# A change to a kernel

A Trainium2 kernel in raw Bass. Each change is traced through the code before it is run; then its result is given, and at the end why.

## The inputs

From the reference program:

~~~python
kernel_name = 'mk_lm_tower_d1_tok_ids1024_r4_f59bf0'
~~~

The reference program's inputs, by name, type and shape:

~~~text
x: int32 [16, 128]
L0_tok_base_weight: float32 [256, 8000]
L0_tok_lora_A: float32 [8000, 16]
L0_tok_lora_B: float32 [16, 256]
L0_attn_Wq: float32 [256, 256]
L0_attn_Wk: float32 [256, 256]
L0_attn_Wv: float32 [256, 512]
L0_attn_Wg: float32 [256, 512]
L0_attn_gk_w1: float32 [256, 16]
L0_attn_gk_w2: float32 [16, 256]
L0_attn_gk_b2: float32 [256]
L0_attn_g_norm_w: float32 [128]
L0_attn_Wo: float32 [512, 256]
L0_ffn_w1: float32 [8, 256, 704]
L0_ffn_w3: float32 [8, 256, 704]
L0_ffn_w2: float32 [8, 704, 256]
~~~

## The kernel

This version passes the check below. Parts that the changes do not touch are left out, as marked.

~~~python
import concourse.bass as bass
from concourse import mybir
from contextlib import ExitStack
B, S, D = 16, 128, 256
VOCAB, RANK = 8000, 16
H, DV, CHUNK = 4, 128, 64
DK = D // H
NV = H * DV
GATE_NORM, EPS = 16.0, 1e-5
E, F = 8, 704
P = 128
KT = D // P
TW = D + RANK
NP = B // 2
PT = 2 * S
FC = -(-F // P)
FT = F - (FC - 1) * P
POS = S // E
ET = B * POS
WCOLS = RANK + 2 * D + 2 * NV
WQK = RANK + 2 * D
C13 = KT * 2 * P
T13 = KT * 2 * FT
W13 = (FC - 1) * C13 + T13
RAW = W13 + FC * D
TABLE_LN_EXP, TABLE_SILU = 6, 18
def need(eng, sem, count):
    if isinstance(count, int) and count <= 0:
        return
    eng.wait_ge(sem, count)
def wait_apart(eng, sem, count, passed):
    need(eng, sem, count)
    eng.sem_inc(passed, 1)
def least(count, top):
    return min(count, top) if isinstance(count, int) else count
def layer_kernel(nc, ids, table, w_attn, w_o, lora_b, w2_bias, g_norm, w13, w2_main, w2_tail,
                 scratch, out):
    f32, f32r, i32 = mybir.dt.float32, mybir.dt.float32r, mybir.dt.int32
    ALU, ACT, AX = mybir.AluOpType, mybir.ActivationFunctionType, mybir.AxisListType
    ctx = ExitStack()
    with ctx:
        def sb(name, shape, dt=f32):
            return ctx.enter_context(nc.sbuf_tensor(name, shape, dt))
        def sem(name):
            return ctx.enter_context(nc.semaphore(name))
# ... lines 46 to 63 left out
        G = sb("G", [P, 2, TW])
        Hres = sb("Hres", [P, B, D])
# ... lines 66 to 69 left out
        stats2 = sb("stats2", [P, 2, 6])
        mv2 = sb("mv2", [P, 2, 2])
# ... lines 72 to 74 left out
        x_hi = sb("x_hi", [P, KT, PT], f32r)
        x_lo = sb("x_lo", [P, KT, PT], f32r)
# ... lines 77 to 79 left out
        sg = sb("sg", [P, 2, NV])
# ... lines 81 to 102 left out
        bank = [ctx.enter_context(nc.psum_tensor(f"bank{n}", [P, 512], f32)) for n in range(8)]
        q_ps, k_ps = bank[0], bank[1]
        xt_ps, xt2_ps = bank[3], bank[2]
# ... lines 106 to 111 left out
        g_ps = [bank[7], bank[6]]
# ... lines 113 to 122 left out
        xt_done, xhi_done, xlo_done = sem("xt_done"), sem("xhi_done"), sem("xlo_done")
# ... lines 124 to 127 left out
        v_done, v_copied, g_done, silu_done = sem("v_done"), sem("v_copied"), sem("g_done"), sem("silu_done")
# ... lines 129 to 131 left out
        wo_done, h2_done, h2_stored = sem("wo_done"), sem("h2_done"), sem("h2_stored")
        bn2_done, mv2_done, veps2_done, rstd2_done, xn2_done = (
            sem("bn2_done"), sem("mv2_done"), sem("veps2_done"), sem("rstd2_done"), sem("xn2_done"))
        xt2_done, x2hi_done, x2lo_done = sem("xt2_done"), sem("x2hi_done"), sem("x2lo_done")
        raw_in = [sem(f"raw_in{s}") for s in range(2)]
# ... lines 137 to 142 left out
        stored = [sem(f"stored{s}") for s in range(2)]
        dve_passed, pool_passed = sem("dve_passed"), sem("pool_passed")
        block = ctx.enter_context(nc.Block())
        def steps(eng, step):
            for i in (-1, 0, 1):
                step(i)
            with eng.Fori(2, NP - 1) as i:
                step(i)
            for i in (NP - 1, NP, NP + 1):
                step(i)
        def on(j):
            return not isinstance(j, int) or 0 <= j < NP
        def experts(eng, expert):
            expert(0, 0)
            expert(1, 1)
            with eng.Fori(1, E // 2) as pair:
                for s in range(2):
                    expert(pair * 2 + s, s)
        def chunk13(c):
            return (c * C13, C13 if c < FC - 1 else T13)
        def chunk2(c):
            return (W13 + c * D, D)
        def rows2(c):
            return P if c < FC - 1 else FT
        def first_chunk(i):
            return not isinstance(i, int) or 0 <= i - 2 < FC
        def first13(c):
            a, n = chunk13(c) if isinstance(c, int) else (c * C13, C13)
            return slice(a, a + n) if isinstance(c, int) else bass.ds(a, n)
        def first2(c):
            rows = slice(0, rows2(c) if isinstance(c, int) else P)
            return rows, slice(W13 + c * D, W13 + (c + 1) * D) if isinstance(c, int) else bass.ds(c * D + W13, D)
        def raw_count(e, s):
            return (e // 2 + 1) * 48 if isinstance(e, int) else (e - s) * 24 + 48
        def x2_view(x2, j):
            return x2[:, :].rearrange("p (e kt i j) -> p kt e i j", e=E, kt=2 * KT, i=POS)[:, :, :, :, bass.ds(j, 1)].rearrange(
                "p kt e i j -> p kt e (i j)")
        def xt2_src():
            return xt2_ps[:, :].rearrange("p (kt e i) -> p kt e i", kt=2 * KT, e=E)
        @block.sync
        def _(sp):
            sp.dma_start(ids_raw[:, :], ids).then_inc(ids_in, 16)
            wa_raw = raw[1][:, 0:KT * WCOLS].rearrange("p (k n) -> p k n", k=KT)
            wa_dram = w_attn.rearrange("(k p) n -> p k n", p=P)
            sp.dma_start(wa_raw[:, :, 0:WQK], wa_dram[:, :, 0:WQK]).then_inc(wa_in, 16)
            sp.dma_start(loraB_sb[:, :], lora_b).then_inc(gates_in, 16)
            sp.dma_start(w2b_sb[:, :], w2_bias).then_inc(gates_in, 16)
            sp.dma_start(gn_sb[:, :], g_norm).then_inc(gn_in, 16)
            for t in range(2):
                sp.wait_ge(gathered[t], 16)
            sp.dma_start(wa_raw[:, :, WQK:WCOLS], wa_dram[:, :, WQK:WCOLS]).then_inc(wa_rest_in, 16)
            sp.dma_start(raw[1][:, KT * WCOLS:KT * WCOLS + H * D].rearrange("p (h n) -> p h n", h=H),
                         w_o.rearrange("(h p) n -> p h n", p=P)).then_inc(wo_in, 16)
            def load_expert(e, s):
                sp.dma_start(raw[s][:, 0:W13], w13[e, :, :]).then_inc(raw_in[s], 16)
                sp.dma_start(raw[s][:, W13:W13 + (FC - 1) * D], w2_main[e, :, :]).then_inc(raw_in[s], 16)
                sp.dma_start(raw[s][0:FT, W13 + (FC - 1) * D:RAW], w2_tail[e, :, :]).then_inc(raw_in[s], 16)
# ... lines 200 to 202 left out
            def store_h2(j):
                sp.wait_ge(h2_done, j + 1)
                sp.dma_start(scratch[:, :, bass.ds(j, 1), :].rearrange("t p j d -> p t (j d)"),
                             Hres[:, bass.ds(j * 2, 2), :]).then_inc(h2_stored, 16)
            with sp.Fori(0, NP) as j:
                store_h2(j)
            sp.wait_ge(h2_stored, 16 * NP)
            def load_residual(e, s):
                sp.dma_start(h_res[:, s, :].rearrange("p (t d) -> p t d", t=2),
                             scratch[:, bass.ds(e * POS, POS), :, :].rearrange("t i j d -> (i j) t d")
                             ).then_inc(res_in[s], 16)
            def store_out(e, s):
                sp.wait_ge(y_done, e + 1)
                sp.dma_start(out[e, :, :] if isinstance(e, int) else
                             out[bass.ds(e, 1), :, :].rearrange("e p n -> p (e n)"),
                             y_out[:, s, :]).then_inc(stored[s], 16)
            sp.wait_ge(x2lo_done, NP)
            load_residual(0, 0)
            load_residual(1, 1)
            def expert(e, s, last=False):
                if not last:
                    sp.wait_ge(w13_lo_done, (e + 1) * FC)
                    sp.wait_ge(w2_lo_done, (e + 1) * FC)
                    if isinstance(e, int):
                        load_expert(e + 2, s)
                    else:
                        sp.dma_start(raw[s][:, 0:W13], w13[bass.ds(e + 2, 1), :, :].rearrange("e p n -> p (e n)")).then_inc(raw_in[s], 16)
                        sp.dma_start(raw[s][:, W13:W13 + (FC - 1) * D], w2_main[bass.ds(e + 2, 1), :, :].rearrange("e p n -> p (e n)")).then_inc(raw_in[s], 16)
                        sp.dma_start(raw[s][0:FT, W13 + (FC - 1) * D:RAW], w2_tail[bass.ds(e + 2, 1), :, :].rearrange("e p n -> p (e n)")).then_inc(raw_in[s], 16)
                store_out(e, s)
                if not last:
                    load_residual(e + 2, s)
# ... lines 235 to 242 left out
        def _(pool):
            def select(n, tile, op, fill, base, step, channel):
                pool.wait_ge(consts, n)
                nc.gpsimd.affine_select(out=tile, in_=tile, compare_op=op, fill=fill, base=base,
                                        pattern=[[step, P]], channel_multiplier=channel).then_inc(consts, 1)
# ... lines 248 to 253 left out
            def gather(j):
                if on(j):
                    for t in range(2):
                        need(pool, gathered[t], 16 * j)
                    nc.gpsimd.tensor_copy(ids_now[:, :], ids_ok[:, bass.ds(j * 2, 2)]).then_inc(ids_sel, 1)
                    need(pool, h_done, j)
                    need(pool, lt_done, j)
                    wait_apart(pool, ids_sel, j + 1, pool_passed)
                    for t in range(2):
                        nc.gpsimd.indirect_dma_start(
                            G[:, t, :], None, table,
                            bass.IndirectOffsetOnAxis(ap=ids_now[:, t:t + 1], axis=0)).then_inc(gathered[t], 16)
            def split_first(c):
                cols = first13(c)
                pool.wait_ge(w13_hi_done, c + 1)
                nc.gpsimd.tensor_tensor(e_lo[:, cols], raw[0][:, cols],
                                        e_hi[:, cols].bitcast(f32), ALU.subtract).then_inc(w13_lo_done, 1)
            def step(i):
                if on(i - 2):
                    j = i - 2
                    need(pool, rstd2_done, j)
                    wait_apart(pool, mv2_done, j + 1, pool_passed)
                    nc.gpsimd.tensor_scalar(veps2[:, :], mv2[:, :, 1], 1.0, EPS, ALU.mult, ALU.add).then_inc(veps2_done, 1)
                    pool.wait_ge(veps2_done, j + 1)
                    need(pool, xn2_done, j)
                    nc.gpsimd.tensor_tensor(rstd2[:, :], veps2[:, :], minus_half[:, 0:2], ALU.pow).then_inc(rstd2_done, 1)
                if on(i + 1):
                    j = i + 1
                    need(pool, rstd_done, j)
                    wait_apart(pool, mv_done, j + 1, pool_passed)
                    nc.gpsimd.tensor_scalar(veps[:, :], mv[:, :, 1], 1.0, EPS, ALU.mult, ALU.add).then_inc(veps_done, 1)
                    pool.wait_ge(veps_done, j + 1)
                    need(pool, xn_done, j)
                    nc.gpsimd.tensor_tensor(rstd[:, :], veps[:, :], minus_half[:, 0:2], ALU.pow).then_inc(rstd_done, 1)
                    if not on(i - 1):
                        gather(j + 1)
                if on(i - 1):
                    j = i - 1
                    for t in range(2):
                        need(pool, rr_done, 2 * j + t - 1)
                        wait_apart(pool, ss_done, 2 * j + t + 1, pool_passed)
                        nc.gpsimd.tensor_scalar(ms[:, t, :], ss[:, t, :], 1.0 / DV, EPS, ALU.mult, ALU.add).then_inc(ms_done, 1)
                        pool.wait_ge(ms_done, 2 * j + t + 1)
                        need(pool, og_done, 2 * j + t - 1)
                        nc.gpsimd.tensor_tensor(rr[:, t, :], ms[:, t, :], minus_half[:, 0:H], ALU.pow).then_inc(rr_done, 1)
                        if t == 0 and on(i + 1):
                            gather(i + 2)
                if first_chunk(i):
                    split_first(i - 2)
            gather(0)
            for i in (-1, 0, 1):
                step(i)
            with pool.Fori(2, NP - 2) as i:
                step(i)
            for i in (NP - 2, NP - 1, NP, NP + 1):
                step(i)
            def expert(e, s):
                for c in range(FC):
                    a, n = chunk13(c)
                    pool.wait_ge(w13_hi_done, (e + 1) * FC + c + 1)
                    nc.gpsimd.tensor_tensor(e_lo[:, a:a + n], raw[1 - s][:, a:a + n],
                                            e_hi[:, a:a + n].bitcast(f32), ALU.subtract).then_inc(w13_lo_done, 1)
            with pool.Fori(0, E // 2 - 1) as pair:
                for s in range(2):
                    expert(pair * 2 + s, s)
            expert(E - 2, 0)
        @block.scalar
        def _(act):
            def copy(dst, src):
                return nc.scalar.activation(dst, src, ACT.Copy)
            def table_set(n):
                act.add_instruction(mybir.InstLoadActFuncSet(
                    name=nc.get_next_instruction_name(), engine=mybir.EngineType.Activation, act_func_set_id=n))
            table_set(TABLE_LN_EXP)
            wa_raw = raw[1][:, 0:KT * WCOLS].rearrange("p (k n) -> p k n", k=KT)
            act.wait_ge(wa_in, 16)
            copy(wa_hi[:, :, 0:WQK], wa_raw[:, :, 0:WQK]).then_inc(wa_hi_done, 1)
            def step(i):
                en, fw, bk, cc = i + 1, i, i - 1, i - 2
                if on(fw):
                    j = fw
                    act.wait_ge(xt_done, j + 1)
                    need(act, v_done, 2 * j)
                    copy(x_hi[:, :, :].rearrange("p k n -> p (k n)"), xt_ps[:, :]).then_inc(xhi_done, 1)
                if isinstance(i, int) and i == 0:
                    act.wait_ge(wa_rest_in, 16)
                    copy(wa_hi[:, :, WQK:], wa_raw[:, :, WQK:]).then_inc(wa_hi_done, 1)
                if on(fw):
                    j = fw
# ... lines 343 to 351 left out
                if first_chunk(i):
                    c = i - 2
                    act.wait_ge(raw_in[0], 48)
                    copy(e_hi[:, first13(c)], raw[0][:, first13(c)]).then_inc(w13_hi_done, 1)
                    rows, cols = first2(c)
                    copy(e_hi[rows, cols], raw[0][rows, cols]).then_inc(w2_hi_done, 1)
                def square(t):
                    j = bk
                    act.wait_ge(pv_done, 2 * j + t + 1)
                    need(act, ss_done, 2 * j + t)
                    nc.scalar.activation(sq[:, :], o_ps[t][:, :], ACT.Square).then_inc(sq_done, 1)
                def o_high(t):
                    j = bk
                    act.wait_ge(ot_done, 2 * j + t + 1)
                    need(act, wo_done, j)
                    copy(o_hi[:, t, :, :].rearrange("p h n -> p (h n)"), o_ps[t][:, :]).then_inc(ohi_done, 1)
                def v_copy(t):
                    j = fw
                    act.wait_ge(v_done, 2 * j + t + 1)
                    need(act, pv_done, 2 * j + t - 1)
                    copy(v_sb[:, t, :], v_ps[:, :]).then_inc(v_copied, 1)
                def silu(t):
                    j = fw
                    act.wait_ge(g_done, 2 * j + t + 1)
                    need(act, og_done, 2 * j + t - 1)
                    nc.scalar.activation(sg[:, t, :], g_ps[t][:, :], ACT.Silu).then_inc(silu_done, 1)
                if on(bk):
                    square(0)
                if on(cc):
                    j = cc
                    act.wait_ge(xt2_done, j + 1)
                    copy(x2_view(x2_hi, j), xt2_src()).then_inc(x2hi_done, 1)
                if on(fw):
                    j = fw
                    act.wait_ge(z_done, j + 1)
                    need(act, gk_done, j)
                    nc.scalar.activation(lsig[:, :], z_ps[:, :], ACT.Abs).then_inc(abs_done, 1)
                    act.wait_ge(abs_done, j + 1)
                    nc.scalar.activation(lsig[:, :], lsig[:, :], ACT.Exp, scale=-1.0).then_inc(exp_done, 1)
                    act.wait_ge(exp_done, j + 1)
                    nc.scalar.activation(lsig[:, :], lsig[:, :], ACT.Ln, bias=1.0).then_inc(ln_done, 1)
                if on(bk):
                    square(1)
                if on(fw):
                    v_copy(0)
                if on(bk):
                    o_high(0)
                if on(fw):
                    j = fw
                    act.wait_ge(cum_done, j + 1)
                    need(act, qg_done, j)
                    nc.scalar.activation(e_pos[:, :, :].rearrange("p k n -> p (k n)"), cum_ps[:, :], ACT.Exp).then_inc(epos_done, 1)
                    need(act, kg_done, j)
                    nc.scalar.activation(e_neg[:, :, :].rearrange("p k n -> p (k n)"), cum_ps[:, :], ACT.Exp, scale=-1.0).then_inc(eneg_done, 1)
                    table_set(TABLE_SILU)
                    silu(0)
                    v_copy(1)
                    silu(1)
                if on(bk):
                    o_high(1)
                if on(fw):
                    table_set(TABLE_LN_EXP)
            for i in (-1, 0, 1):
                step(i)
            with act.Fori(2, NP - 1) as i:
                step(i)
            for i in (NP - 1, NP, NP + 1):
                step(i)
            table_set(TABLE_SILU)
            def w13_high(e, s, c):
                a, n = chunk13(c)
                if c == 0:
                    act.wait_ge(raw_in[1 - s], raw_count(e + 1, 1 - s))
                act.wait_ge(up_done, e * FC + c + 1)
                copy(e_hi[:, a:a + n], raw[1 - s][:, a:a + n]).then_inc(w13_hi_done, 1)
            def w2_high(e, s, c):
                a, n = chunk2(c)
                act.wait_ge(down_done, e * FC + c + 1)
                copy(e_hi[0:rows2(c), a:a + n], raw[1 - s][0:rows2(c), a:a + n]).then_inc(w2_hi_done, 1)
            def expert(e, s, before=True, after=True):
                for c in range(FC):
                    n = e * FC + c
                    r = rows2(c)
                    act.wait_ge(up_done, n + 1)
                    need(act, mul_done, n - 2)
                    w = c % 3 * ET
                    nc.scalar.activation(s_act[0:r, w:w + ET], gu_ps[c % 3][0:r, 0:ET], ACT.Silu).then_inc(act_done, 1)
                    if after:
                        w13_high(e, s, c)
                    if c >= 2 and after:
                        w2_high(e, s, c - 2)
                    if c < 2 and before:
                        w2_high(e - 1, 1 - s, FC - 2 + c)
# ... lines 445 to 452 left out
        def _(dve):
# ... lines 454 to 461 left out
            dve.wait_ge(ids_done, 1)
            nc.vector.tensor_tensor(ids_f[:, :], ids_raw[:, :], ids_f[:, :], ALU.add).then_inc(ids_done, 1)
            dve.wait_ge(ids_done, 2)
            nc.vector.tensor_scalar(ids_ok[:, :], ids_f[:, :], 0.0, float(VOCAB - 1), ALU.max, ALU.min).then_inc(ids_done, 1)
            wa_raw = raw[1][:, 0:KT * WCOLS].rearrange("p (k n) -> p k n", k=KT)
            wo_raw = raw[1][:, KT * WCOLS:KT * WCOLS + H * D]
            wo_hi2 = wo_hi[:, :, :].rearrange("p h n -> p (h n)")
            wo_lo2 = wo_lo[:, :, :].rearrange("p h n -> p (h n)")
            wo_scaled, wo_hi_done = sem("wo_scaled"), sem("wo_hi_done")
            def wa_low(part, cols):
                dve.wait_ge(wa_hi_done, part)
                nc.vector.tensor_tensor(wa_lo[:, :, cols], wa_raw[:, :, cols],
                                        wa_hi[:, :, cols].bitcast(f32), ALU.subtract).then_inc(wa_lo_done, 1)
            wa_low(1, slice(0, WQK))
            def norm(src, j, stats, mv, bn_done, mv_done, rstd_done, xn_done):
                for t in range(2):
                    last = nc.vector.bn_stats(stats[:, t, :], src[:, bass.ds(2 * j + t, 1), :].rearrange("p o d -> p (o d)"))
                last.then_inc(bn_done, 1)
                need(dve, rstd_done, j)
                need(dve, xn_done, j)
                wait_apart(dve, bn_done, j + 1, dve_passed)
                for t in range(2):
                    last = nc.vector.bn_aggr(mv[:, t, :], stats[:, t, :])
                last.then_inc(mv_done, 1)
            def normed(dst, src, j, mv, rstd, xn_done):
                for t in range(2):
                    last = nc.vector.tensor_scalar(
                        dst[:, t, :], src[:, bass.ds(2 * j + t, 1), :].rearrange("p o d -> p (o d)"),
                        mv[:, t, 0:1], rstd[:, t:t + 1], ALU.subtract, ALU.mult)
                last.then_inc(xn_done, 1)
            def step(i):
                en, fw, bk, cc = i + 1, i, i - 1, i - 2
                if on(fw):
                    dve.wait_ge(xhi_done, fw + 1)
                    nc.vector.tensor_tensor(x_lo[:, :, :].rearrange("p k n -> p (k n)"), xt_ps[:, :],
                                            x_hi[:, :, :].rearrange("p k n -> p (k n)").bitcast(f32),
                                            ALU.subtract).then_inc(xlo_done, 1)
                if isinstance(i, int) and i == 0:
                    wa_low(2, slice(WQK, WCOLS))
                if on(cc):
                    j = cc
                    dve.wait_ge(wo_done, j + 1)
                    rows = Hres[:, bass.ds(2 * j, 2), :]
                    nc.vector.tensor_tensor(rows, rows, wo_ps[:, :].rearrange("p (t d) -> p t d", t=2), ALU.add).then_inc(h2_done, 1)
                    need(dve, mv2_done, j)
                    wait_apart(dve, h2_done, j + 1, dve_passed)
                    norm(Hres, j, stats2, mv2, bn2_done, mv2_done, rstd2_done, xn2_done)
                if on(bk):
                    j = bk
                    dve.wait_ge(a_done, j + 1)
                    dve.wait_ge(consts, 9)
                    need(dve, pv_done, 2 * j)
                    for r in range(2):
                        nc.vector.tensor_tensor(
                            am[:, r, :, :, :].rearrange("p a b t -> p (a b) t"),
                            a_ps[r][:, :].rearrange("p (n t) -> p n t", t=P),
                            mask[:, :].unsqueeze(1).broadcast_to([P, 4, P]), ALU.mult).then_inc(am_done, 1)
                if on(cc):
                    j = cc
                    dve.wait_ge(rstd2_done, j + 1)
                    need(dve, xt2_done, j)
                    normed(xn2, Hres, j, mv2, rstd2, xn2_done)
                if on(en):
                    j = en
                    dve.wait_ge(lora_done, j + 1)
                    for t in range(2):
                        dve.wait_ge(gathered[t], 16 * j + 16)
                    nc.vector.tensor_tensor(Hres[:, bass.ds(2 * j, 2), :], G[:, :, 0:D],
                                            lora_ps[:, :].rearrange("p (t d) -> p t d", t=2), ALU.add).then_inc(h_done, 1)
                    need(dve, mv_done, j)
                    wait_apart(dve, h_done, j + 1, dve_passed)
                    norm(Hres, j, stats, mv, bn_done, mv_done, rstd_done, xn_done)
                def sums(t):
                    j = bk
                    dve.wait_ge(sq_done, 2 * j + t + 1)
                    need(dve, ms_done, 2 * j + t - 1)
                    nc.vector.tensor_reduce(ss[:, t, :], sq[:, :].rearrange("p (h n) -> p h n", h=H), AX.X,
                                            ALU.add).then_inc(ss_done, 1)
                def gated(t):
                    j = bk
                    dve.wait_ge(rr_done, 2 * j + t + 1)
                    dve.wait_ge(silu_done, 2 * j + t + 1)
                    need(dve, ot_done, 2 * j + t - 1)
                    for h in range(H):
                        cols = slice(h * DV, (h + 1) * DV)
                        last = nc.vector.scalar_tensor_tensor(og[:, t, cols], o_ps[t][:, cols], rr[:, t, h:h + 1],
                                                              sg[:, t, cols], ALU.mult, ALU.mult)
                    last.then_inc(og_done, 1)
                def o_low(t):
                    j = bk
                    dve.wait_ge(ohi_done, 2 * j + t + 1)
                    nc.vector.tensor_tensor(o_lo[:, t, :, :].rearrange("p h n -> p (h n)"), o_ps[t][:, :],
                                            o_hi[:, t, :, :].rearrange("p h n -> p (h n)").bitcast(f32),
                                            ALU.subtract).then_inc(olo_done, 1)
                if on(cc):
                    j = cc
                    dve.wait_ge(x2hi_done, j + 1)
                    nc.vector.tensor_tensor(x2_view(x2_lo, j), xt2_src(), x2_view(x2_hi, j).bitcast(f32),
                                            ALU.subtract).then_inc(x2lo_done, 1)
                if on(bk):
                    sums(0)
                if on(fw):
# ... lines 564 to 566 left out
                    nc.vector.scalar_tensor_tensor(gk[:, :, :].rearrange("p a b -> p (a b)"), z_ps[:, :], 0.0,
                                                   lsig[:, :], ALU.min, ALU.subtract).then_inc(gk_done, 1)
                if first_chunk(i):
                    c = i - 2
                    rows, cols = first2(c)
                    dve.wait_ge(w2_hi_done, c + 1)
                    nc.vector.tensor_tensor(e_lo[rows, cols], raw[0][rows, cols], e_hi[rows, cols].bitcast(f32),
                                            ALU.subtract).then_inc(w2_lo_done, 1)
                if on(en):
                    j = en
# ... lines 577 to 597 left out
                if isinstance(i, int) and i == 0:
# ... lines 599 to 603 left out
                    dve.wait_ge(wo_hi_done, 1)
                    nc.vector.tensor_tensor(wo_lo2, wo_raw, wo_hi2.bitcast(f32), ALU.subtract).then_inc(wa_lo_done, 1)
            for i in (-1, 0, 1):
                step(i)
# ... lines 608 to 611 left out
            def w2_low(e, s, c):
                a, n = chunk2(c)
                r = rows2(c)
                dve.wait_ge(w2_hi_done, (e + 1) * FC + c + 1)
                nc.vector.tensor_tensor(e_lo[0:r, a:a + n], raw[1 - s][0:r, a:a + n],
                                        e_hi[0:r, a:a + n].bitcast(f32), ALU.subtract).then_inc(w2_lo_done, 1)
            def result(e, s):
                dve.wait_ge(down_done, (e + 1) * FC)
                dve.wait_ge(res_in[s], (e // 2 + 1) * 16 if isinstance(e, int) else (e - s) * 8 + 16)
                need(dve, stored[s], (e // 2) * 16 if isinstance(e, int) else (e - s) * 8)
                for t in range(2):
                    last = nc.vector.tensor_tensor(y_out[:, s, t * D:(t + 1) * D], y_ps[t][:, 0:D],
                                                   h_res[:, s, t * D:(t + 1) * D], ALU.add)
                last.then_inc(y_done, 1)
            def expert(e, s, before=True, after=True):
                for c in range(FC):
                    n = e * FC + c
                    r = rows2(c)
                    w = c % 3 * ET
                    if c == 1 and before:
                        result(e - 1, 1 - s)
                    dve.wait_ge(act_done, n + 1)
                    need(dve, hlo_done, n - 2)
                    up = gu_ps[c % 3][:, ET:2 * ET] if r == P else gu_ps[c % 3][FT:2 * FT, 0:ET]
                    nc.vector.tensor_tensor(h32[0:r, w:w + ET], s_act[0:r, w:w + ET], up, ALU.mult).then_inc(mul_done, 1)
                    dve.wait_ge(mul_done, n + 1)
                    need(dve, down_done, n - 2)
                    nc.vector.tensor_copy(h_hi[0:r, w:w + ET], h32[0:r, w:w + ET]).then_inc(hhi_done, 1)
                    dve.wait_ge(hhi_done, n + 1)
                    nc.vector.tensor_tensor(h_lo[0:r, w:w + ET], h32[0:r, w:w + ET],
                                            h_hi[0:r, w:w + ET].bitcast(f32), ALU.subtract).then_inc(hlo_done, 1)
                    if c >= 2 and after:
                        w2_low(e, s, c - 2)
                    if c < 2 and before:
                        w2_low(e - 1, 1 - s, FC - 2 + c)
# ... lines 647 to 655 left out
        def _(pe):
            mm = nc.tensor.matmul
            def split_mm(out, w_pairs, x_pairs):
                n = len(w_pairs)
                for k, ((wh, wl), (xh, xl)) in enumerate(zip(w_pairs, x_pairs)):
                    mm(out, wh, xh, start=k == 0, stop=False)
                    mm(out, wh, xl, start=False, stop=False)
                    last = mm(out, wl, xh, start=False, stop=k == n - 1)
                return last
            COL_Q, COL_K, COL_G, COL_V = RANK, RANK + D, RANK + 2 * D, RANK + 2 * D + NV
            def weights(c0, n):
                return [(wa_hi[:, k, c0:c0 + n], wa_lo[:, k, c0:c0 + n]) for k in range(KT)]
            def tokens(c0, n):
                return [(x_hi[:, k, c0:c0 + n], x_lo[:, k, c0:c0 + n]) for k in range(KT)]
            pe.wait_ge(consts, 9)
            pe.wait_ge(gates_in, 32)
            def step(i):
                en, fw, bk, cc = i + 1, i, i - 1, i - 2
                if on(fw):
                    j = fw
                    pe.wait_ge(xn_done, j + 1)
                    need(pe, olo_done, 2 * j - 3)
                    for t in range(2):
                        for k in range(KT):
                            last = nc.tensor.transpose(xt_ps[:, k * PT + t * S:k * PT + (t + 1) * S],
                                                       xn[:, t, k * P:(k + 1) * P], ident[:, :])
                    last.then_inc(xt_done, 1)
                def output_projection(t):
                    j = cc
                    if isinstance(j, int) and j == 0:
                        pe.wait_ge(wa_lo_done, 3)
                    need(pe, silu_done, least(2 * j + 3, 2 * NP))
                    pe.wait_ge(olo_done, 2 * j + t + 1)
                    return split_mm(wo_ps[:, t * D:(t + 1) * D],
                                    [(o_hi[:, t, h, :], o_lo[:, t, h, :]) for h in range(H)],
                                    [(wo_hi[:, h, :], wo_lo[:, h, :]) for h in range(H)])
                def lora_transpose():
                    j = en
                    for t in range(2):
                        pe.wait_ge(gathered[t], 16 * j + 16)
                    need(pe, xg_copied, j)
                    for t in range(2):
                        last = nc.tensor.transpose(small_ps[0:RANK, t * S:(t + 1) * S], G[:, t, D:TW], ident[:, :])
                    last.then_inc(lt_done, 1)
                def lora():
                    j = en
                    pe.wait_ge(lt_copied, j + 1)
                    need(pe, h2_done, j - 2)
                    for t in range(2):
                        last = mm(lora_ps[:, t * D:(t + 1) * D], loraT[:, t * S:(t + 1) * S], loraB_sb[:, :],
                                  start=True, stop=True)
                    last.then_inc(lora_done, 1)
                if on(cc):
                    output_projection(0)
                if on(bk):
                    j = bk
                    pe.wait_ge(kg_done, j + 1)
                    pe.wait_ge(v_copied, 2 * j + 2)
                    for t in range(2):
                        for m in range(2):
                            for r in range(2):
                                rows = slice(r * DK, (r + 1) * DK)
                                cols = slice((t * 2 + m) * P, (t * 2 + m + 1) * P)
                                last = mm(a_ps[r][:, cols], kg[rows, m, t * S:(t + 1) * S],
                                          qg[rows, m, t * S:(t + 1) * S], start=True, stop=True)
                    last.then_inc(a_done, 1)
                if on(cc):
                    output_projection(1).then_inc(wo_done, 1)
                if on(fw):
                    j = fw
                    pe.wait_ge(xlo_done, j + 1)
                    if isinstance(j, int) and j == 0:
                        pe.wait_ge(wa_lo_done, 1)
                    need(pe, silu_done, 2 * j)
                    split_mm(small_ps[0:RANK, PT:2 * PT], weights(0, RANK), tokens(0, PT)).then_inc(xg_done, 1)
                if on(fw):
                    j = fw
                    need(pe, qg_done, j)
                    for m in range(KT):
                        last = split_mm(q_ps[:, m * PT:(m + 1) * PT], weights(COL_Q + m * P, P), tokens(0, PT))
                    last.then_inc(q_done, 1)
                if on(en):
                    lora_transpose()
                if on(fw):
                    j = fw
                    need(pe, kg_done, j)
                    for m in range(KT):
                        last = split_mm(k_ps[:, m * PT:(m + 1) * PT], weights(COL_K + m * P, P), tokens(0, PT))
                    last.then_inc(k_done, 1)
                if on(en):
                    lora()
                def values(t):
                    j = bk
                    pe.wait_ge(am_done, 2 * j + 2)
                    if t == 0:
                        need(pe, xlo_done, least(j + 2, NP))
                        need(pe, olo_done, 2 * j - 1)
                    else:
                        need(pe, x2lo_done, j)
                        need(pe, olo_done, 2 * j)
                    for h in range(H):
                        last = mm(o_ps[t][:, h * DV:(h + 1) * DV], am[:, h % 2, t, h // 2, :],
                                  v_sb[:, t, h * DV:(h + 1) * DV], start=True, stop=True)
                    last.then_inc(pv_done, 1)
                def output_gate(t):
                    j = fw
                    if isinstance(j, int) and j == 0:
                        pe.wait_ge(wa_lo_done, 2)
                    if t == 0:
                        need(pe, h_done, least(j + 2, NP))
                        need(pe, h2_done, j - 1)
                    else:
                        pe.wait_ge(xg_copied, j + 1)
                        need(pe, lt_copied, least(j + 2, NP))
                    split_mm(g_ps[t][:, :], tokens(t * S, S), weights(COL_G, NV)).then_inc(g_done, 1)
                def v_proj(t):
                    j = fw
                    if t == 0:
                        need(pe, am_done, 2 * j)
                    else:
                        pe.wait_ge(v_copied, 2 * j + 1)
                    split_mm(v_ps[:, :], tokens(t * S, S), weights(COL_V, NV)).then_inc(v_done, 1)
                def o_transpose(t):
                    j = bk
                    pe.wait_ge(og_done, 2 * j + t + 1)
                    for h in range(H):
                        last = nc.tensor.transpose(o_ps[t][:, h * P:(h + 1) * P], og[:, t, h * DV:(h + 1) * DV], ident[:, :])
                    last.then_inc(ot_done, 1)
                if on(bk):
                    values(0)
                if on(cc):
                    j = cc
                    pe.wait_ge(xn2_done, j + 1)
                    pe.wait_ge(olo_done, 2 * j + 2)
                    for t in range(2):
                        for k in range(KT):
                            last = nc.tensor.transpose(xt2_ps[:, k * PT + t * S:k * PT + (t + 1) * S],
                                                       xn2[:, t, k * P:(k + 1) * P], ident[:, :])
                    last.then_inc(xt2_done, 1)
                if on(fw):
                    j = fw
                    pe.wait_ge(xg_copied, j + 1)
                    need(pe, am_done, 2 * j - 1)
                    for t in range(2):
                        last = mm(z_ps[:, t * D:(t + 1) * D], xgT[:, t * S:(t + 1) * S], w2b_sb[:, :],
                                  start=True, stop=True)
                    last.then_inc(z_done, 1)
                    output_gate(0)
                if on(bk):
                    values(1)
                if on(fw):
                    v_proj(0)
                if on(fw):
                    j = fw
                    pe.wait_ge(gk_done, j + 1)
                    for t in range(2):
                        for m in range(KT):
                            last = mm(cum_ps[:, m * PT + t * S:m * PT + (t + 1) * S], gk[:, t, m * P:(m + 1) * P],
                                      cum_w[:, :], start=True, stop=True)
                    last.then_inc(cum_done, 1)
                if on(bk):
                    o_transpose(0)
                if on(fw):
                    v_proj(1)
                    output_gate(1)
                if on(bk):
                    o_transpose(1)
            steps(pe, step)
            pe.wait_ge(x2lo_done, NP)
            def up(e, c):
                n = e * FC + c
                pe.wait_ge(w13_lo_done, n + 1)
                need(pe, mul_done, n - 2)
                a, _ = chunk13(c)
                xs = [(x2_hi[:, bass.ds(e * KT * ET + k * ET, ET)], x2_lo[:, bass.ds(e * KT * ET + k * ET, ET)])
                      for k in range(KT)]
                parts = 2 if c < FC - 1 else 1
                width = 2 * P // parts if c < FC - 1 else 2 * FT
                width = P
                for g in range(parts):
                    at = [a + k * parts * P + g * P for k in range(KT)]
                    last = split_mm(gu_ps[c % 3][:, g * ET:(g + 1) * ET],
                                    [(e_hi[:, o:o + width], e_lo[:, o:o + width]) for o in at], xs)
                last.then_inc(up_done, 1)
# ... lines 840 to 855 left out
            def expert(e, s, before=True):
                for c in range(FC):
                    up(e, c)
                    if c >= 2:
                        down(e, c - 2)
                    elif before:
                        down(e - 1, FC - 2 + c)
# ... lines 863 to 869 left out
def kernel(x, L0_tok_base_weight, L0_tok_lora_A, L0_tok_lora_B, L0_attn_Wq, L0_attn_Wk, L0_attn_Wv,
# ... lines 871 to 875 left out
    def a(v):
        return np.asarray(v)
    def chunks(w):
        w = a(w).reshape(E, KT, P, F)
        full = w[:, :, :, :(FC - 1) * P].reshape(E, KT, P, FC - 1, P).transpose(0, 2, 3, 1, 4)
        return full, w[:, :, :, (FC - 1) * P:].transpose(0, 2, 1, 3)
# ... lines 882 to 898 left out
    args = [nc.dram_tensor(k, v.shape, mybir.dt.from_np(v.dtype), kind="ExternalInput").ap() for k, v in arrays.items()]
    scratch = nc.dram_tensor("scratch", [2, S, B // 2, D], mybir.dt.float32, kind="Internal").ap()
    out = nc.dram_tensor("out", [E, P, 2 * D], mybir.dt.float32, kind="ExternalOutput").ap()
# ... lines 902 to 906 left out
~~~

## The check

Each version is built for the chip and then run in the instruction-level simulator with its race detector on. The run must end, and the outputs must be finite and agree with the reference within bounds. A version can fail by a data race, a semaphore race, a deadlock, NaN or inf, wrong values, a read of memory that it has not written, or a refusal by the build. The simulator fills memory that was never written with NaN and refuses most reads of bytes that still belong to an earlier tile. The race detector takes semaphore waits and drains, with what follows from them, as order. Queue order serves between TensorE's matmuls and transposes, except in the row-tile case below; on another engine it does not order a compute instruction's write after an earlier compute instruction's read, whatever the distance. It also counts as data races, when nothing orders them, two engines on one PSUM bank and 32-partition quadrant, reads included; two matmuls from different row tiles of one tiling mode into one bank and quadrant; and two Pool instructions in which different Q7 cores both read or both write the same 16 partitions, the cores being counted from each operand's start partition. A wait on an engine's compute instruction covers its earlier compute instructions. Most reads of SBUF or PSUM bytes last written under another tensor's name are refused, padding included.

## Change 1, to the kernel above

~~~diff
--- before.py
+++ after.py
@@ -152,6 +152,10 @@
                 step(i)
         def on(j):
             return not isinstance(j, int) or 0 <= j < NP
+        def late(j):
+            return isinstance(j, int) and j == NP - 1
+        def gate_bank(j, t):
+            return g_ps[1 - t if late(j) else t]
         def experts(eng, expert):
             expert(0, 0)
             expert(1, 1)
@@ -324,7 +328,6 @@
             def table_set(n):
                 act.add_instruction(mybir.InstLoadActFuncSet(
                     name=nc.get_next_instruction_name(), engine=mybir.EngineType.Activation, act_func_set_id=n))
-            table_set(TABLE_LN_EXP)
             wa_raw = raw[1][:, 0:KT * WCOLS].rearrange("p (k n) -> p k n", k=KT)
             act.wait_ge(wa_in, 16)
             copy(wa_hi[:, :, 0:WQK], wa_raw[:, :, 0:WQK]).then_inc(wa_hi_done, 1)
@@ -370,12 +373,15 @@
                     act.wait_ge(v_done, 2 * j + t + 1)
                     need(act, pv_done, 2 * j + t - 1)
                     copy(v_sb[:, t, :], v_ps[:, :]).then_inc(v_copied, 1)
-                def silu(t):
-                    j = fw
+                def silu(j, t):
                     act.wait_ge(g_done, 2 * j + t + 1)
                     need(act, og_done, 2 * j + t - 1)
-                    nc.scalar.activation(sg[:, t, :], g_ps[t][:, :], ACT.Silu).then_inc(silu_done, 1)
-                if on(bk):
+                    nc.scalar.activation(sg[:, t, :], gate_bank(j, t)[:, :], ACT.Silu).then_inc(silu_done, 1)
+                if on(fw):
+                    table_set(TABLE_LN_EXP)
+                if on(bk):
+                    if late(fw - 1):
+                        silu(NP - 1, 0)
                     square(0)
                 if on(cc):
                     j = cc
@@ -391,6 +397,8 @@
                     act.wait_ge(exp_done, j + 1)
                     nc.scalar.activation(lsig[:, :], lsig[:, :], ACT.Ln, bias=1.0).then_inc(ln_done, 1)
                 if on(bk):
+                    if late(fw - 1):
+                        silu(NP - 1, 1)
                     square(1)
                 if on(fw):
                     v_copy(0)
@@ -404,20 +412,19 @@
                     need(act, kg_done, j)
                     nc.scalar.activation(e_neg[:, :, :].rearrange("p k n -> p (k n)"), cum_ps[:, :], ACT.Exp, scale=-1.0).then_inc(eneg_done, 1)
                     table_set(TABLE_SILU)
-                    silu(0)
+                    if not late(fw):
+                        silu(fw, 0)
                     v_copy(1)
-                    silu(1)
+                    if not late(fw):
+                        silu(fw, 1)
                 if on(bk):
                     o_high(1)
-                if on(fw):
-                    table_set(TABLE_LN_EXP)
             for i in (-1, 0, 1):
                 step(i)
             with act.Fori(2, NP - 1) as i:
                 step(i)
             for i in (NP - 1, NP, NP + 1):
                 step(i)
-            table_set(TABLE_SILU)
             def w13_high(e, s, c):
                 a, n = chunk13(c)
                 if c == 0:
@@ -757,17 +764,16 @@
                         last = mm(o_ps[t][:, h * DV:(h + 1) * DV], am[:, h % 2, t, h // 2, :],
                                   v_sb[:, t, h * DV:(h + 1) * DV], start=True, stop=True)
                     last.then_inc(pv_done, 1)
-                def output_gate(t):
-                    j = fw
+                def output_gate(j, t):
                     if isinstance(j, int) and j == 0:
                         pe.wait_ge(wa_lo_done, 2)
-                    if t == 0:
+                    if gate_bank(j, t) is bank[7]:
                         need(pe, h_done, least(j + 2, NP))
-                        need(pe, h2_done, j - 1)
+                        need(pe, h2_done, i - 1)
                     else:
                         pe.wait_ge(xg_copied, j + 1)
                         need(pe, lt_copied, least(j + 2, NP))
-                    split_mm(g_ps[t][:, :], tokens(t * S, S), weights(COL_G, NV)).then_inc(g_done, 1)
+                    split_mm(gate_bank(j, t)[:, :], tokens(t * S, S), weights(COL_G, NV)).then_inc(g_done, 1)
                 def v_proj(t):
                     j = fw
                     if t == 0:
@@ -781,8 +787,12 @@
                     for h in range(H):
                         last = nc.tensor.transpose(o_ps[t][:, h * P:(h + 1) * P], og[:, t, h * DV:(h + 1) * DV], ident[:, :])
                     last.then_inc(ot_done, 1)
+                if late(fw - 1):
+                    output_gate(NP - 1, 0)
                 if on(bk):
                     values(0)
+                if late(fw - 1):
+                    output_gate(NP - 1, 1)
                 if on(cc):
                     j = cc
                     pe.wait_ge(xn2_done, j + 1)
@@ -800,7 +810,8 @@
                         last = mm(z_ps[:, t * D:(t + 1) * D], xgT[:, t * S:(t + 1) * S], w2b_sb[:, :],
                                   start=True, stop=True)
                     last.then_inc(z_done, 1)
-                    output_gate(0)
+                    if not late(fw):
+                        output_gate(j, 0)
                 if on(bk):
                     values(1)
                 if on(fw):
@@ -817,7 +828,8 @@
                     o_transpose(0)
                 if on(fw):
                     v_proj(1)
-                    output_gate(1)
+                    if not late(fw):
+                        output_gate(fw, 1)
                 if on(bk):
                     o_transpose(1)
             steps(pe, step)
~~~

### Trace

1. The hunks in order.
 - Block helpers: `late(j)` is true only for the Python int NP-1. `gate_bank(j, t)` swaps g_ps[0] (bank[7]) and g_ps[1] (bank[6]) for that pair.
 - Activation start: the first `table_set(TABLE_LN_EXP)` is removed.
 - Activation step: `silu` takes j and reads `gate_bank`. The LN_EXP load moves to before `square(0)`, under `on(fw)`. `silu(NP-1, 0)` comes before `square(0)` and `silu(NP-1, 1)` before `square(1)`, when fw-1 is NP-1. The in-step silus are skipped when fw is NP-1.
 - Activation tail: the LN_EXP load at step end and the final SILU load are removed.
 - TensorE `output_gate(j, t)`: writes `gate_bank`, and chooses its waits by bank. `h2_done` is now counted as i - 1.
 - TensorE step: the last pair's two gates move to the next step, around `values(0)`. The in-step calls are guarded by `not late(fw)`.

2. Constants: B = 16, so NP = 8 and the last pair is 7. `steps` on TensorE runs i = -1, 0, 1 as ints, a Fori over 2..6, then 7, 8, 9 as ints. The Activation queue uses the same split. Inside the Fori, i is not an int, so `late` is False and the normal gates run. At i = -1, `late(-2)` is False, at i = 0 `late(-1)` is False, and at i = 1 `late(0)` is False. The new path is reached at i = 7 (`late(fw)`) and i = 8 (`late(fw - 1)`) only.

3. First trips, i = 0. TensorE calls `output_gate(0, 0)`. `gate_bank(0, 0)` is g_ps[0], the same Python object as bank[7], so the identity test holds and the waits are `h_done` ≥ 2 and `h2_done` ≥ -1 (none), as before. t = 1 takes the else branch: `xg_copied` ≥ 1 and `lt_copied` ≥ 2. The `wa_lo_done` ≥ 2 wait stays. Nothing changes for TensorE here. Middle trip, i = 4: `h2_done` ≥ i - 1 = 3, equal to the old j - 1 since j = fw = i.

4. Tables. Is a function run under the wrong set? In step 0 the load of LN_EXP comes before Abs, Exp and Ln, and SILU is loaded before `silu(0, 0)`. In step 1 the x_hi copy runs under SILU, and copy is filler in every set according to the Trainium skill's ScalarE page. LN_EXP is loaded before `square(0)`. In step 8 no load occurs, since `on(8)` is False, so SILU stays from step 7 and serves both late silus and the expert phase. Square is also used under SILU there; the skill's "cheap functions" list does not name square among its examples, though it puts square in the 1-ULP group with identity and relu. The very first wa_hi copy now precedes any load; the skill does not say what a Copy with no loaded set does. This stays a small doubt.

5. Is `silu_done` still reached by everyone who waits on it? Its printed increments are one per `silu` call. After Activation step 6, pairs 0..6 give 14. At step 7, `if not late(fw)` skips both, so it stays at 14. Pair 7 adds 15 and 16 in step 8.

6. Waiters on `silu_done`. TensorE in step 7, before the xg product: `need(pe, silu_done, 2 * j)` with j = 7 is 14, met. VectorE `gated(t)` for bk = 7 in step 8: 15 and 16, which depend on the late silus. TensorE `output_projection`: `need(pe, silu_done, least(2 * j + 3, 2 * NP))` with j = cc = i - 2.
 - i = 2: j is a loop expression, so the count is 2·0 + 3 = 3, pair 1's t = 0, issued in step 1. Met.
 - i = 7: j = 5, min(13, 16) = 13, pair 6's t = 0, issued in step 6. Met.
 - i = 8: j = 6, min(15, 16) = 15, pair 7's t = 0. This one was produced in step 7 before the change and is now produced in step 8.

7. Where in TensorE's step 8 does the wait for 15 stand relative to the gate that feeds it? Order at i = 8, with fw = 8 and en = 9 off, bk = 7, cc = 6:
 - the x transposes are off;
 - `if on(cc): output_projection(0)` first waits `silu_done` ≥ 15;
 - then the `kg_done`/`a_ps` matmuls;
 - then `output_projection(1)`, again ≥ 15;
 - then `if late(fw - 1): output_gate(NP - 1, 0)`, which is the matmul that raises `g_done` to 15.
 The gate is behind the wait on the same queue. A TensorE sequencer blocked on a semaphore wait issues nothing after it; the reordering the Trainium skill grants is only LDWEIGHTS pulled ahead of in-flight matmuls.

8. Can `silu_done` reach 15 otherwise? `silu(NP - 1, 0)` begins with `act.wait_ge(g_done, 2 * j + t + 1)`, that is 15. `g_done` is incremented only by `output_gate`, and pairs 0..6 leave it at 14. Step 7's calls are guarded by `if not late(fw)`, with fw = 7, so neither runs. The declarations show `g_done` and `silu_done` as plain semaphores. Some parts are left out (Activation lines 343 to 351, VectorE 577 to 597), but the printed code already accounts for exactly two increments per pair. An additional hidden increment would upset counts such as 2 * j in the passing version. So TensorE waits for Activation, and Activation waits for TensorE.

9. Does anything fail before that point? Removed from TensorE step 7 are the waits `h_done` ≥ 8, `h2_done` ≥ 6 and `lt_copied` ≥ 8. `xg_copied` ≥ 8 is still waited by the z matmuls. In step 7 neither g bank receives a gate product, so bank[6] and bank[7] have fewer writers. `v_proj(0)`, `cum_ps` and `v_proj(1)` keep their own waits (`am_done` 14, `gk_done` 8, `v_copied` 15). Their bank assignments are partly left out, so a hidden reliance on the dropped waits cannot be judged. Activation in step 7: `v_copy(1)` waits `v_done` 16, raised by `v_proj(1)`, which no longer has a gate around it. Both queues therefore reach step 8.

10. The rest of the new code in step 8. The late gate on bank[6] waits `xg_copied` 8 and `lt_copied` 8, both reachable. The one on bank[7] waits `h_done` 8 and `h2_done` ≥ 7, which needs `wo_done` 7 from `output_projection(1)` earlier in the same step. That would be consistent with the bank swap, but it is never reached. x_hi and x_lo still hold pair 7, as no step 8 copy occurs. New operands have the same shapes and memories as before, so no build refusal shows.

11. Weighing: the cycle is certain on every schedule. TensorE step 8 stops at `silu_done` ≥ 15 with the value at 14, and Activation stops at `g_done` ≥ 15 with the value at 14. VectorE, Pool and sync then starve behind them. The doubts over the first Copy and over dropped waits in step 7 are only possible. The forecast is a deadlock.

Verdict before the run: it deadlocks (chance of passing: 3 in 100).

### Result

The version deadlocked.

~~~text
DeadlockException: Deadlock detected!
simulate(): machine quiescent with 6 timeline(s) still parked — deadlock:
  Core 0: PE waits for ACT, ACT waits for PE.
  The program has branches, so an instruction said to be still to come may never run.
  Core 0: PE is stuck at I-2454 (EventSemaphore, just before kernel.py:668): silu_done (Sem143) is 14 and must be >= 15. ACT I-747 (Activation, kernel.py:379) would add 1, but comes 1 instruction after I-746, where ACT is stuck; 1 more instruction would add to it.
  Core 0: ACT is stuck at I-746 (EventSemaphore, just before kernel.py:379): g_done (Sem142) is 14 and must be >= 15. PE I-2498 (Matmult, kernel.py:670) would add 1, but comes 41 instructions after I-2454, where PE is stuck; 1 more instruction would add to it.
  Core 0: PL is stuck at I-414 (EventSemaphore, just before kernel.py:280): mv2_done (Sem159) is 6 and must be >= 7. DVE I-1418 (BNStatsAggregate, kernel.py:491) would add 1, but comes 7 instructions after I-1407, where DVE is stuck; 1 more instruction would add to it.
  Core 0: SP is stuck at I-3184 (FusedRegOps, just before kernel.py:209): h2_done (Sem156) is 6 and must be >= 7. DVE I-1407 (TensorTensor, kernel.py:512) would add 1, but DVE is stuck at it; 1 more instruction would add to it.
  Core 0: DVE is stuck at I-1407 (TensorTensor, kernel.py:512): wo_done (Sem155) is 6 and must be >= 7. PE I-2490 (Matmult, kernel.py:670) would add 1, but comes 34 instructions after I-2454, where PE is stuck; 1 more instruction would add to it.
~~~

## Trying a fix

Steps 6 to 8 found this: PE at I-2454 waits for `silu_done` 15 in `output_projection`, while ACT at I-746 waits for `g_done` 15, whose gate comes 41 instructions later. At that place only pair 6's count, 14, can be asked for.

~~~diff
--- before.py
+++ after.py
@@ -692,5 +692,5 @@
                     if isinstance(j, int) and j == 0:
                         pe.wait_ge(wa_lo_done, 3)
-                    need(pe, silu_done, least(2 * j + 3, 2 * NP))
+                    need(pe, silu_done, 2 * NP - 2 if late(j + 1) else least(2 * j + 3, 2 * NP))
                     pe.wait_ge(olo_done, 2 * j + t + 1)
                     return split_mm(wo_ps[:, t * D:(t + 1) * D],
~~~

Count 14 is complete in step 7, so the projection of pair 6 proceeds. Bank[7] holds no unread gate then; `xn2_done` 6 covers the earlier read of `wo_ps`. The late gate there still waits for `h2_done` 7, and step 9 still waits for `silu_done` 16. Left-out bank assignments, and Square under the SILU set, which the deadlock kept from running, are the remaining risks; both look small. Chance of passing: 87 in 100.

The patched version passed the check.

The pass confirms that the cycle is gone and that no second fault showed in the simulator; the patched version was not run on a chip. It cures the fault and gives up nothing: TensorE's step 7 already waits for 14. Activation raises that count in its step 6, so "complete in step 7" is one step late. "only pair 6's count, 14, can be asked for" is too strict, since 13 is reachable too. The line that places `wo_ps` is left out; that it lies in bank[7] is inferred from the printed waits.

## Why change 1 failed

The deciding rule comes from the code and the message: an engine blocked on a wait does not reach the matmul behind it. The Trainium skill's TensorE page lets only LDWEIGHTS pass in-flight matmuls, so a chip would likely hang too (not run). Before the change, pair 7's first gate and Silu ran in step 7, ahead of the step 8 wait that counts that Silu.

The trace in hindsight. Step 7 decided it, with the order of TensorE's step 8, and step 8 closed the cycle. Step 8 set aside left-out increments by inference, and the message confirms both values.

The patched version still begins with the Copy of step 4's doubt and still lacks, in TensorE's step 7, the three waits that step 9 gives as removed; the late gates ask for `h_done` 8, `lt_copied` 8 and `h2_done` 7 in step 8. Its pass shows that neither fails the check, and that the outputs, with Square run under the SILU set, stay within bounds in the simulator. It does not settle what a chip does with that Square or with a first Copy before any table load. A pass of the build normally puts a load before every activation that needs one, which step 4 did not weigh.

To carry over. When a producer is moved later, recompute with numbers every wait whose count depends on it. See whether any stands before the moved producer on its own queue, or before an instruction on another queue that the producer waits for.
